# A change to a kernel

A Trainium2 kernel in raw Bass for eight cores. Each change is traced through the code before it is run; then its result is given, and at the end why.

## The inputs

From the reference program:

~~~python
kernel_name = 'mk_sandwich_d1_jaxref_1024_d296aa'
def setup_inputs(seed: int = 0):
    np.random.seed(seed)
    _w = jnp.asarray
    def _L0_attn_setup():
        import jax, jax.numpy as jnp
        import numpy as np
        D = 1024
        H = 16
        S = 2048
        B = 2
        LN_EPS = 1e-05
        key = jax.random.key(seed)
        ks = jax.random.split(key, 8)
        x = jax.random.normal(ks[0], (B, S, D), dtype=jnp.float32)
        W_w = jax.random.normal(ks[1], (3 * D, D), dtype=jnp.float32) * 0.02
        W_b = jnp.zeros((3 * D,), dtype=jnp.float32)
        proj_w = jax.random.normal(ks[2], (D, D), dtype=jnp.float32) * 0.02
        proj_b = jnp.zeros((D,), dtype=jnp.float32)
        ln_g = jnp.ones((D,), dtype=jnp.float32)
        ln_b = jnp.zeros((D,), dtype=jnp.float32)
        rpb = jax.random.normal(ks[3], (2 * S - 1, H), dtype=jnp.float32)
        return {'x': x, 'W_w': W_w, 'W_b': W_b, 'proj_w': proj_w, 'proj_b': proj_b, 'ln_g': ln_g, 'ln_b': ln_b, 'rpb': rpb}
    _L0_attn_in = _L0_attn_setup()
    def _L0_ffn_setup():
        import jax, jax.numpy as jnp
        import numpy as np
        HIDDEN = 1024
        INNER = 4096
        def _weight_quant(w):
            scale = 1.0 / jnp.clip(jnp.mean(jnp.abs(w)), 1e-05)
            wq = jnp.clip(jnp.round(w * scale), -1.0, 1.0) / scale
            return w + jax.lax.stop_gradient(wq - w)
        def _act_quant(x):
            scale = 127.0 / jnp.clip(jnp.max(jnp.abs(x), axis=-1, keepdims=True), 1e-05)
            xq = jnp.clip(jnp.round(x * scale), -128.0, 127.0) / scale
            return x + jax.lax.stop_gradient(xq - x)
        def _bitlinear(x, w):
            return jnp.einsum('bsi,oi->bso', _act_quant(x), _weight_quant(w))
        key = jax.random.key(seed)
        k0, k1, k2, k3 = jax.random.split(key, 4)
        x = jax.random.normal(k0, (4, 2048, HIDDEN), dtype=jnp.float32)
        w_gate = jax.random.normal(k1, (INNER, HIDDEN), dtype=jnp.float32) / np.sqrt(HIDDEN)
        w_up = jax.random.normal(k2, (INNER, HIDDEN), dtype=jnp.float32) / np.sqrt(HIDDEN)
        w_down = jax.random.normal(k3, (HIDDEN, INNER), dtype=jnp.float32) / np.sqrt(INNER)
        return {'x': x, 'w_gate': w_gate, 'w_up': w_up, 'w_down': w_down}
    _L0_ffn_in = _L0_ffn_setup()
    _d = {
        "L0_attn_x": _L0_attn_in["x"],
        "L0_attn_W_w": _L0_attn_in["W_w"],
        "L0_attn_W_b": _L0_attn_in["W_b"],
        "L0_attn_proj_w": _L0_attn_in["proj_w"],
        "L0_attn_proj_b": _L0_attn_in["proj_b"],
        "L0_attn_ln_g": _L0_attn_in["ln_g"],
        "L0_attn_ln_b": _L0_attn_in["ln_b"],
        "L0_attn_rpb": _L0_attn_in["rpb"],
        "L0_ffn_w_gate": _L0_ffn_in["w_gate"],
        "L0_ffn_w_up": _L0_ffn_in["w_up"],
        "L0_ffn_w_down": _L0_ffn_in["w_down"],
    }
    _x0 = _d["L0_attn_x"]
    _d["L0_attn_x"] = jax.random.normal(jax.random.fold_in(jax.random.key(seed), 1), (8, 2048, 1024), dtype=_x0.dtype)
    del _x0
    return _d
~~~

## The kernel

This version passes the check below. Parts that the changes do not touch are left out, as marked.

~~~python
import numpy as np
from contextlib import ExitStack
import concourse.bass as bass
import concourse.mybir as mybir
from concourse.ap import AP
from concourse.bass_utils import run_bass_kernel_spmd
from concourse.alu_op_type import AluOpType
F32 = mybir.dt.float32
BF16 = mybir.dt.bfloat16
F8 = mybir.dt.float8e4
I32 = mybir.dt.int32
AF = mybir.ActivationFunctionType
AX = mybir.AxisListType
OP = AluOpType
D = 1024
H = 16
INNER = 4096
S = 2048
NT = S // 128
NP = H // 2
R = 2 * S - 1
NEG = -1.0e30
GROUPS = [(hp, qd, kt) for hp in range(NP) for qd in range(4) for kt in range(4 * qd + 4)]
NG = len(GROUPS)
PER_PAIR = NG // NP
LAG = 2
def first_of_quarter(gg):
    return GROUPS[gg][2] == 0
def last_of_quarter(gg):
    return GROUPS[gg][2] == 4 * GROUPS[gg][1] + 3
def quarter_of(gg):
    return GROUPS[gg][0] * 4 + GROUPS[gg][1]
def end_of_quarter(q):
    return PER_PAIR * (q // 4) + (4, 12, 24, 40)[q % 4]
def columns(gg):
    _, qd, kt = GROUPS[gg]
    j = max(0, kt - 4 * qd)
# ... lines 38 to 44 stand in the diff
def units_by(gg):
    return U_EARLY + (NU - U_EARLY) * _COLS[gg + 1] // _COLS[NG]
def group_of_unit(u):
    return min(gg for gg in range(NG) if units_by(gg) > u)
def small_uses():
    order, at = [], {}
    for f in range(4):
        order += [("q", 0, f), ("k", 0, f)]
    ready = {m: group_of_unit(32 * (UNITS.index(("sum", m)) + 1) - 1) + 4 for m in range(3)}
    for gg in range(NG):
        if last_of_quarter(gg):
            hp, qd, _ = GROUPS[gg]
            at[gg] = len(order)
# ... lines 58 to 64 stand in the diff
    return order, at
SMALL, SMALL_AT = small_uses()
def small_index(kind, a, b):
    return SMALL.index((kind, a, b))
class Own:
    def __init__(self, sem):
        self.sem = sem
        self.n = 0
    def inc(self, ins):
        self.n += 1
        ins.then_inc(self.sem, 1)
    def wait(self, E):
        E.wait_ge(self.sem, self.n)
def build():
    nc = bass.Bass("TRN2", target_bir_lowering=False)
# ... lines 80 to 86 stand in the diff
    projb_row = din("projb_row", [1, D])
    lng_row = din("lng_row", [1, D])
    lnb_row = din("lnb_row", [1, D])
    rpbmt = din("rpbmt", [H * R])
    wgT = din("wgT", [D, INNER])
# ... lines 92 to 98 stand in the diff
    wu_dram = nc.dram_tensor("wu_q", [D, INNER], F8, kind="Internal").ap()
    wd_dram = nc.dram_tensor("wd_q", [INNER, D], F8, kind="Internal").ap()
    st = ExitStack()
    with st:
        def sem(nm):
            return st.enter_context(nc.semaphore(nm))
# ... lines 105 to 118 stand in the diff
                                                 sem("v_mv2"), sem("p_rs2"))
        v_x1, v_mv3, p_rs3, v_sx, a_xi, v_xq = (sem("v_x1"), sem("v_mv3"), sem("p_rs3"), sem("v_sx"),
                                                sem("a_xi"), sem("v_xq"))
        t_tr, a_tr = sem("t_tr"), sem("a_tr")
        t_gu, a_silu, v_prod, v_sg, a_gi, v_gq = (sem("t_gu"), sem("a_silu"), sem("v_prod"), sem("v_sg"),
                                                  sem("a_gi"), sem("v_gq"))
        v_mvo, p_rso, a_o, p_fin, s_out = sem("v_mvo"), sem("p_rso"), sem("a_o"), sem("p_fin"), sem("s_out")
        place, offset = {}, {}
        def region(start, parts):
            for nm, shape, dt, size in parts:
                n = size * int(np.prod(shape[1:]))
                start = (start + 31) // 32 * 32
                place[nm] = nc.alloc_sbuf_tensor_at(nm, shape, dt, offset=start)
                offset[nm] = start
# ... lines 133 to 139 stand in the diff
            ("wsum", [128, 3], F32, 4), ("mw", [128, 3], F32, 4), ("th", [128, 3], F32, 4), ("nth", [128, 3], F32, 4),
            ("mv1", [128, 2], F32, 4), ("rs1", [128, 1], F32, 4), ("mv2", [128, 2], F32, 4), ("rs2", [128, 1], F32, 4),
# ... lines 142 to 145 left out
        e1 = region(e0, [("oT", [128, NP, S], BF16, 2), ("wproj_bf", [128, 8, D], BF16, 2)])
        e2 = region(e1, [("wg_sb", [128, 8, INNER], F8, 1)])
# ... lines 148 to 157 stand in the diff
                         ("x1b", [128, 3, D], F32, 4), ("xq_tm", [128, D], BF16, 2), ("xq_fm", [128, 2, 8, 128], BF16, 2),
                         ("gu", [128, INNER], F32, 4), ("g_act", [128, 2, 512], BF16, 2), ("gq_tm", [128, 2, D], BF16, 2),
                         ("gq_fm", [128, 32, 128], BF16, 2), ("ob", [128, D], F32, 4),
# ... lines 161 to 164 left out
        (id_bf, j_bf, ones_bf, ones_f, wb_sb, wbq_sb, neghalf, mask_sb) = (place[n] for n in (
            "id_bf", "j_bf", "ones_bf", "ones_f", "wb_sb", "wbq_sb", "neghalf", "mask_sb"))
        (mvx, rsx, nbx, st6, wacc, wsum, mw, th, nth) = (place[n] for n in (
            "mvx", "rsx", "nbx", "st6", "wacc", "wsum", "mw", "th", "nth"))
        (mv1, rs1, mv2, rs2, mv3, rs3, c2, sx, rsg, rsu) = (place[n] for n in (
            "mv1", "rs1", "mv2", "rs2", "mv3", "rs3", "c2", "sx", "rsg", "rsu"))
        (mx, mg, sg, rsd, mvo, rso, bo, to) = (place[n] for n in ("mx", "mg", "sg", "rsd", "mvo", "rso", "bo", "to"))
        (oT, wproj_bf, wg_sb, x_sb, wv_bf, xn_fm, wu_sb, v_sb, k_sb, w2) = (place[n] for n in (
            "oT", "wproj_bf", "wg_sb", "x_sb", "wv_bf", "xn_fm", "wu_sb", "v_sb", "k_sb", "w2"))
        (p_sb, wqk_bf, osb, rec, chunk, c1, stage, xn_bf, bv_bc) = (place[n] for n in (
            "p_sb", "wqk_bf", "osb", "rec", "chunk", "c1", "stage", "xn_bf", "bv_bc"))
# ... lines 176 to 180 left out
        with ExitStack() as m:
            ps_v = [psum(m, f"ps_v{i}", [128, D]) for i in range(2)]
            ps_tr = [psum(m, f"ps_tr{i}", [128, D], BF16) for i in range(2)]
            ps_sm = [psum(m, f"ps_sm{i}", [128, 512]) for i in range(2)]
        with ExitStack() as m:
            ps_s = [psum(m, f"ps_s{i}", [128, 2, 512]) for i in range(2)]
            ps_o = psum(m, "ps_o", [128, 512])
            ps_den = psum(m, "ps_den", [128, 512])
        with ExitStack() as m:
            ps_g = [psum(m, f"ps_g{i}", [128, 512]) for i in range(2)]
            ps_u = [psum(m, f"ps_u{i}", [128, 512]) for i in range(2)]
            ps_dn = psum(m, "ps_dn", [128, D])
            ps_pj = psum(m, "ps_pj", [128, 512])
# ... lines 194 to 199 stand in the diff
            return u - 128
        def row_block(mat, i):
            if mat == 2:
# ... lines 203 to 208 left out
        def sync_program(E):
            for t in range(4):
                E.dma_start(out=x_sb[:, t, :], in_=x_in[t * 128:(t + 1) * 128, :]).then_inc(l_x[t], 16)
            E.dma_start(out=wb_sb[:], in_=wb_pc).then_inc(l_const, 16)
            E.dma_start(out=mask_sb[:], in_=mask_in).then_inc(l_const, 16)
            E.dma_start(out=bv_bc[:], in_=AP(wbv_row.tensor, 0, [[0, 128], [1, D]])).then_inc(l_bv, 16)
# ... lines 215 to 258 stand in the diff
            E.dma_start(out=b_bc[:], in_=AP(lnb_row.tensor, 0, [[0, 128], [1, D]])).then_inc(l_bc, 16)
            def load_down(pi):
# ... lines 261 to 284 left out
            store_out(NT - 1)
            E.wait_ge(s_out, 16 * NT)
# ... lines 287 to 308 stand in the diff
                own.inc(E.tensor_scalar(rsx[:, t:t + 1], mvx[:, t, 1:2], 1e-5, None, OP.add))
                own.wait(E)
                own.inc(E.tensor_tensor(rsx[:, t:t + 1], rsx[:, t:t + 1], neghalf[:], OP.pow))
                own.wait(E)
# ... lines 313 to 330 stand in the diff
                own.wait(E)
                E.tensor_tensor(rs[:], rs[:], neghalf[:], OP.pow).then_inc(done, 1)
            def rstd_out(t):
                E.wait_ge(v_mvo, t + 1)
                own.inc(E.tensor_tensor(to[:], mvo[:, 1:2], rsd[:, t:t + 1], OP.mult))
                own.wait(E)
                own.inc(E.tensor_tensor(to[:], to[:], rsd[:, t:t + 1], OP.mult))
                own.wait(E)
                own.inc(E.tensor_scalar(to[:], to[:], 1e-5, None, OP.add))
                own.wait(E)
                own.inc(E.tensor_tensor(to[:], to[:], neghalf[:], OP.pow))
                own.wait(E)
                own.inc(E.tensor_tensor(rso[:], to[:], rsd[:, t:t + 1], OP.mult))
                own.wait(E)
                own.inc(E.tensor_tensor(to[:], mvo[:, 0:1], rso[:], OP.mult))
                own.wait(E)
                E.tensor_tensor(bo[:], c2[:, t:t + 1], to[:], OP.subtract).then_inc(p_rso, 1)
            def add_residual(t):
                E.wait_ge(a_o, t + 1)
                E.tensor_tensor(ob[:], ob[:], x1b[:, t % 3, :], OP.add).then_inc(p_fin, 1)
            def add_bias(t):
                if t < NT:
                    E.wait_ge(a_xpb, t + 1)
                    E.tensor_tensor(yb[:], yb[:], pb_bc[:], OP.add).then_inc(p_xpb, 1)
            E.wait_ge(l_bc, 48)
            add_bias(0)
            for t in range(-1, NT + 2):
# ... lines 358 to 360 left out
                if t + 1 < NT:
                    rstd(t + 1, mv1, rs1, v_mv1, p_rs1)
                    rstd(t + 1, mv2, rs2, v_mv2, p_rs2)
# ... lines 364 to 370 stand in the diff
                if t >= 2:
                    E.wait_ge(a_xtr, t - 1)
                for c in range(8):
                    mm = E.transpose(ps_tr[t % 2][:, c * 128:(c + 1) * 128], xn_bf[:, t % 2, c * 128:(c + 1) * 128], id_bf[:])
                mm.then_inc(t_xtr, 1)
            def values(t):
                if t == 0:
                    E.wait_ge(l_wv, 16 * 8)
# ... lines 379 to 381 left out
                for kc in range(8):
                    for fh in range(2):
                        mm = E.matmul(ps_v[t % 2][:, fh * 512:(fh + 1) * 512], xn_fm[:, kc, t * 128:(t + 1) * 128],
                                      wv_bf[:, kc, fh * 512:(fh + 1) * 512], start=(kc == 0), stop=(kc == 7))
                mm.then_inc(t_v, 1)
# ... lines 387 to 402 stand in the diff
                transpose_x(t)
                if t >= 4 and t % 4 == 0:
# ... lines 405 to 412 left out
            def scores(gg):
                hp, qd, kt = GROUPS[gg]
                n, j = columns(gg)
                q0 = qd * 512 + j
                b0 = q0 - kt * 128
                if gg < 2:
                    E.wait_ge(v_v, NT)
# ... lines 420 to 434 stand in the diff
                quarter = quarter_of(gg)
                E.wait_ge(a_exp, gg + 1)
                if kt == 0:
                    if quarter == 0:
# ... lines 439 to 453 stand in the diff
                if gg >= LAG:
                    weigh_values(gg - LAG)
                    if last_of_quarter(gg - LAG):
                        for n in SMALL_AT[gg - LAG]:
                            small(n)
            def project(t, fh):
# ... lines 460 to 462 left out
                for hp in range(NP):
                    mm = E.matmul(ps_pj[:], oT[:, hp, t * 128:(t + 1) * 128], wproj_bf[:, hp, fh * 512:(fh + 1) * 512],
                                  start=(hp == 0), stop=(hp == NP - 1))
                mm.then_inc(t_pj, 1)
            def transpose_xq(t):
                E.wait_ge(v_xq, t + 1)
                E.wait_ge(a_tr, place_xq(t))
                for c in range(8):
                    mm = E.transpose(ps_t3[:, c * 128:(c + 1) * 128], xq_tm[:, c * 128:(c + 1) * 128], id_bf[:])
                mm.then_inc(t_tr, 1)
            def transpose_gu(t, j):
                E.wait_ge(v_gq, 4 * t + j + 1)
                E.wait_ge(a_tr, place_gu(t, j))
                for c in range(8):
                    mm = E.transpose(ps_t3[:, c * 128:(c + 1) * 128], gq_tm[:, j % 2, c * 128:(c + 1) * 128], id_bf[:])
                mm.then_inc(t_tr, 1)
            def gate_up(t, k):
# ... lines 480 to 488 left out
                for kc in range(8):
                    mm = E.matmul(ps_u[k % 2][:], xq_fm[:, t % 2, kc, :], wu_sb[:, kc, k * 512:(k + 1) * 512],
                                  start=(kc == 0), stop=(kc == 7))
                mm.then_inc(t_gu, 1)
            def down(t, i):
# ... lines 494 to 498 left out
                for kc in range(4 * i, 4 * i + 4):
                    for fh in range(2):
                        mm = E.matmul(ps_dn[:, fh * 512:(fh + 1) * 512], gq_fm[:, kc, :],
                                      wd_sb[:, pi % 4, kc - 4 * i, fh * 512:(fh + 1) * 512],
# ... lines 503 to 510 stand in the diff
            E.wait_ge(l_wu, 32)
# ... lines 512 to 518 stand in the diff
                        gate_up(t, k)
# ... lines 520 to 528 left out
        def vector_program(E):
            own = Own(v_own)
            E.memset(ones_f[:], 1.0)
            E.memset(ones_bf[:], 1.0).then_inc(v_set, 1)
            def stats_x(t):
# ... lines 534 to 536 left out
                own.wait(E)
                E.bn_aggr(mvx[:, t, :], st6[:, t % 2, :]).then_inc(v_mvx, 1)
            def norm_x(t):
# ... lines 540 to 542 left out
                E.tensor_scalar(xn_bf[:, t % 2, :], x_sb[:, t % 4, :], mvx[:, t, 0:1], rsx[:, t:t + 1],
                                OP.subtract, OP.mult).then_inc(v_xn, 1)
            def keep_values(t):
                E.wait_ge(t_v, t + 1)
# ... lines 547 to 596 stand in the diff
                    stats_x(t + 1)
# ... lines 598 to 644 stand in the diff
                if fh == 0:
                    E.wait_ge(p_xpb, t + 1)
                E.tensor_tensor(yb[:, cols], ps_pj[:], yb[:, cols], OP.add).then_inc(v_y, 1)
            def row_stats(of, mv, done):
                E.bn_stats(st6[:, 0, 0:6], of[:, 0:512])
                own.inc(E.bn_stats(st6[:, 0, 6:12], of[:, 512:1024]))
                own.wait(E)
# ... lines 652 to 655 left out
            def norm_y(t):
                E.wait_ge(p_rs1, t + 1)
                own.inc(E.scalar_tensor_tensor(yb[:], yb[:], mv1[:, 0:1], g_bc[:], OP.subtract, OP.mult))
                own.wait(E)
                own.inc(E.scalar_tensor_tensor(yb[:], yb[:], rs1[:], b_bc[:], OP.mult, OP.add))
                own.wait(E)
                row_stats(yb, mv2, v_mv2)
            def residual(t):
# ... lines 664 to 668 left out
                E.scalar_tensor_tensor(x1b[:, t % 3, :], yb[:], rs2[:], xr[:], OP.mult, OP.add).then_inc(v_x1, 1)
                E.wait_ge(v_x1, t + 1)
                row_stats(x1b[:, t % 3, :], mv3, v_mv3)
            def scale_x1(t):
# ... lines 673 to 675 left out
                own.wait(E)
                own.inc(E.reduce_max(s1, yb[:], axis=AX.X, apply_absolute_value=True))
                own.wait(E)
                own.inc(E.tensor_scalar(s1, s1, 1e-5, None, OP.max))
                own.wait(E)
                E.scalar_tensor_tensor(rsg[:, t:t + 1], s1, 1.0 / 127.0, mw[:, 0:1], OP.mult, OP.mult)
                own.inc(E.scalar_tensor_tensor(rsu[:, t:t + 1], s1, 1.0 / 127.0, mw[:, 1:2], OP.mult, OP.mult))
                own.wait(E)
                own.inc(E.reciprocal(s1, s1))
                own.wait(E)
                E.tensor_scalar(s1, s1, 127.0, None, OP.mult).then_inc(v_sx, 1)
# ... lines 687 to 691 left out
            def product(t, k):
# ... lines 693 to 695 left out
                E.tensor_tensor(gu[:, k * 512:(k + 1) * 512], g_act[:, k % 2, :], ps_u[k % 2][:], OP.mult).then_inc(v_prod, 1)
# ... lines 697 to 701 left out
            def scale_gu(t):
                own.wait(E)
                own.inc(E.reduce_max(mg[:, 0:1], mx[:, t % 2, :], axis=AX.X))
                own.wait(E)
                own.inc(E.tensor_scalar(mg[:, 1:2], mg[:, 0:1], rsu[:, t:t + 1], 1e-5, OP.mult, OP.max))
                own.wait(E)
                E.scalar_tensor_tensor(rsd[:, t:t + 1], mg[:, 1:2], 1.0 / 127.0, mw[:, 2:3], OP.mult, OP.mult)
                own.inc(E.reciprocal(mg[:, 0:1], mg[:, 1:2]))
                own.wait(E)
                E.scalar_tensor_tensor(sg[:, t:t + 1], mg[:, 0:1], 127.0, rsu[:, t:t + 1], OP.mult, OP.mult).then_inc(v_sg, 1)
# ... lines 712 to 731 left out
            for t in range(NT + 2):
# ... lines 733 to 769 left out
                if t < NT:
# ... lines 771 to 773 left out
                    round_gu(t, 0)
# ... lines 775 to 802 stand in the diff
                E.wait_ge(l_xr, 16 * (t + 1))
                if t:
                    E.wait_ge(v_xq, t)
                E.activation(yb[:], xr[:], AF.Identity, bias=nbx[:, t:t + 1], scale=rsx[:, t:t + 1]).then_inc(a_xpb, 1)
            def integers_x(t):
                E.wait_ge(v_sx, t + 1)
                E.activation(yb_i[:], yb[:], AF.Identity, scale=sx[:, t:t + 1]).then_inc(a_xi, 1)
# ... lines 810 to 821 left out
            def silu(t, k):
# ... lines 823 to 826 left out
                E.activation(g_act[:, k % 2, :], ps_g[k % 2][:], AF.Silu, scale=rsg[:, t:t + 1]).then_inc(a_silu, 1)
            def integers_gu(t, j):
                if j == 0:
                    E.wait_ge(v_sg, t + 1)
                cols = slice(j * 1024, (j + 1) * 1024)
                E.activation(gu_i[:, cols], gu[:, cols], AF.Identity, scale=sg[:, t:t + 1]).then_inc(a_gi, 1)
            def scale_out(t):
# ... lines 834 to 836 left out
                E.activation(ob[:], ps_dn[:], AF.Identity, bias=bo[:], scale=rso[:]).then_inc(a_o, 1)
# ... lines 838 to 862 left out
        with nc.Block() as block:
            @block.tensor
            def _(E):
                tensor_program(E)
            @block.vector
            def _(E):
                vector_program(E)
            @block.scalar
            def _(E):
                scalar_program(E)
            @block.gpsimd
            def _(E):
                gpsimd_program(E)
            @block.sync
            def _(E):
# ... lines 878 to 880 left out
def _host_inputs(L0_attn_W_w, L0_attn_W_b, L0_attn_proj_w, L0_attn_proj_b,
                 L0_attn_ln_g, L0_attn_ln_b, L0_attn_rpb,
                 L0_ffn_w_gate, L0_ffn_w_up, L0_ffn_w_down):
    f = np.asarray
    Ww = f(L0_attn_W_w, dtype=np.float32)
# ... lines 886 to 892 stand in the diff
        "projb_row": np.ascontiguousarray(f(L0_attn_proj_b, dtype=np.float32).reshape(1, 1024)),
        "lng_row": np.ascontiguousarray(f(L0_attn_ln_g, dtype=np.float32).reshape(1, 1024)),
        "lnb_row": np.ascontiguousarray(f(L0_attn_ln_b, dtype=np.float32).reshape(1, 1024)),
        "rpbmt": np.ascontiguousarray(rpb[::-1, :].T).reshape(-1),
        "wgT": np.ascontiguousarray(f(L0_ffn_w_gate, dtype=np.float32).T),
# ... lines 898 to 906 stand in the diff
           L0_attn_ln_g, L0_attn_ln_b, L0_attn_rpb, L0_ffn_w_gate, L0_ffn_w_up,
           L0_ffn_w_down):
    x = np.asarray(L0_attn_x, dtype=np.float32)
# ... lines 910 to 923 left out
~~~

## The check

Each version is built for the chip and then run in the instruction-level simulator with its race detector on. The run must end, and the outputs must be finite and agree with the reference within bounds. A version can fail by a data race, a semaphore race, a deadlock, NaN or inf, wrong values, a read of memory that it has not written, or a refusal by the build. The simulator fills memory that was never written with NaN and refuses most reads of bytes that still belong to an earlier tile.

## Change 1, to the kernel above

~~~diff
--- before.py
+++ after.py
@@ -38,7 +38,7 @@
     return 512 - 128 * j, 128 * j
 UNITS = [("sum", 0), ("sum", 1), ("sum", 2), ("quant", 0), ("quant", 1), ("quant", 2)]
 NU = 32 * len(UNITS)
-U_EARLY = 8
+U_EARLY = 10
 _COLS = [0]
 for _g in range(NG):
     _COLS.append(_COLS[-1] + columns(_g)[0])
@@ -58,7 +58,7 @@
             if hp + 1 < NP:
                 order += [("q", hp + 1, qd), ("k", hp + 1, qd)]
             for m in range(3):
-                if m in ready and gg >= ready[m]:
+                if m in ready and gg >= ready[m] + 8:
                     order.append(("mean", m, 0))
                     del ready[m]
             at[gg] = range(at[gg], len(order))
@@ -80,7 +80,8 @@
     def din(name, shape):
         return nc.dram_tensor(name, shape, F32, kind="ExternalInput").ap()
     x_in = din("x", [S, D])
-    wqkvT = din("wqkvT", [D, 3 * D])
+    wqk = din("wqk", [NP, 128, 2 * D])
+    wvT = din("wvT", [D, D])
     wb_pc = din("wb_pc", [128, 24])
     wbv_row = din("wbv_row", [1, D])
     wprojT = din("wprojT", [D, D])
@@ -92,7 +93,7 @@
     wuT = din("wuT", [D, INNER])
     wdT = din("wdT", [INNER, D])
     id_in = din("id_in", [128, 128])
-    j_in = din("j_in", [128, 128])
+    j_in = din("j_in", [128, 64])
     mask_in = din("mask_in", [128, 128])
     out = nc.dram_tensor("out", [S, D], F32, kind="ExternalOutput").ap()
     rpb_dram = nc.dram_tensor("rpb_bf", [H * R], BF16, kind="Internal").ap()
@@ -105,14 +106,15 @@
         def sems(nm, n):
             return [sem(nm + str(i)) for i in range(n)]
         v_own, a_own, p_own = sem("v_own"), sem("a_own"), sem("p_own")
-        l_const, l_constp, v_set, l_bv, l_rpb = sem("l_const"), sem("l_constp"), sem("v_set"), sem("l_bv"), sem("l_rpb")
+        l_const, l_id, l_j, v_set, l_bv, l_rpb = (sem("l_const"), sem("l_id"), sem("l_j"), sem("v_set"), sem("l_bv"),
+                                                  sem("l_rpb"))
         l_x, v_mvx, p_rsx, v_xn = sems("l_x", 4), sem("v_mvx"), sem("p_rsx"), sem("v_xn")
         t_xtr, a_xtr, l_wv, t_v, v_v = sem("t_xtr"), sem("a_xtr"), sem("l_wv"), sem("t_v"), sem("v_v")
-        l_wqk, t_sm, v_sm = sem("l_wqk"), sem("t_sm"), sem("v_sm")
-        l_w2, v_w2 = sems("l_w2", 2), sem("v_w2")
-        t_s, a_exp, t_pv, a_ln, a_rec, v_osb, v_o = (sem("t_s"), sem("a_exp"), sem("t_pv"), sem("a_ln"),
-                                                     sem("a_rec"), sem("v_osb"), sem("v_o"))
-        l_ch, v_wu, v_wsum, s_st = sems("l_ch", 3), sem("v_wu"), sem("v_wsum"), sems("s_st", 4)
+        l_wqk, t_sm, a_sm, v_mean = sems("l_wqk", 2), sem("t_sm"), sem("a_sm"), sem("v_mean")
+        l_w2, p_w2 = sems("l_w2", 2), sem("p_w2")
+        t_s, a_exp, t_pv, a_ln, a_rec, a_osb, p_o = (sem("t_s"), sem("a_exp"), sem("t_pv"), sem("a_ln"),
+                                                     sem("a_rec"), sem("a_osb"), sem("p_o"))
+        l_ch, v_wu, v_wsum, v_c1, s_st = sems("l_ch", 4), sem("v_wu"), sem("v_wsum"), sem("v_c1"), sems("s_st", 2)
         l_wp, l_wu, l_wd, t_wd = sem("l_wp"), sem("l_wu"), sems("l_wd", 4), sem("t_wd")
         l_bc, l_xr, a_xpb, p_xpb = sem("l_bc"), sem("l_xr"), sem("a_xpb"), sem("p_xpb")
         t_pj, v_y, v_mv1, p_rs1, v_mv2, p_rs2 = (sem("t_pj"), sem("v_y"), sem("v_mv1"), sem("p_rs1"),
@@ -133,7 +135,7 @@
                 start += n
             return start
         e0 = region(16512, [
-            ("id_bf", [128, 128], BF16, 2), ("j_bf", [128, 128], BF16, 2), ("ones_bf", [128, 64], BF16, 2),
+            ("id_bf", [128, 128], BF16, 2), ("j_bf", [128, 64], BF16, 2), ("ones_bf", [128, 64], BF16, 2),
             ("ones_f", [128, 128], F32, 4), ("wb_sb", [128, 24], F32, 4), ("wbq_sb", [128, 8], F32, 4),
             ("neghalf", [128, 1], F32, 4), ("mvx", [128, NT, 2], F32, 4), ("rsx", [128, NT], F32, 4),
             ("nbx", [128, NT], F32, 4), ("st6", [128, 2, 12], F32, 4), ("wacc", [128, 3, 32], F32, 4),
@@ -148,10 +150,10 @@
         region(e1, [("x_sb", [128, 4, D], F32, 4), ("wv_bf", [128, 8, D], BF16, 2)])
         e3 = region(e2, [("xn_fm", [128, 8, S], BF16, 2)])
         region(e2, [("wu_sb", [128, 8, INNER], F8, 1)])
-        e4 = region(e3, [("v_sb", [128, NT, D], BF16, 2), ("k_sb", [128, 2, S], BF16, 2), ("w2", [128, 2, 2, S], BF16, 2)])
-        e5 = region(e4, [("p_sb", [128, 4, 2, 512], BF16, 2), ("wqk_bf", [128, 2, 8, 128], BF16, 2),
-                         ("osb", [128, 512], F32, 4), ("rec", [128, 512], F32, 4), ("chunk", [128, 3, D], F32, 4),
-                         ("c1", [128, D], BF16, 2), ("stage", [128, 4, D], F8, 1)])
+        e4 = region(e3, [("v_sb", [128, NT, D], BF16, 2), ("k_sb", [128, 2, S], BF16, 2), ("w2", [128, 2, S + 64], BF16, 2)])
+        e5 = region(e4, [("p_sb", [128, 3, 2, 512], BF16, 2), ("osb", [128, 512], F32, 4),
+                         ("rec", [128, 512], F32, 4), ("wqk_bf", [128, 2, 2, 8, 128], BF16, 2), ("chunk", [128, 4, D], F32, 4),
+                         ("c1", [128, 2, D], BF16, 2), ("stage", [128, 2, D], F8, 1)])
         region(e4, [("xn_bf", [128, 2, D], BF16, 2), ("bv_bc", [128, D], F32, 4)])
         e6 = region(e5, [("mask_sb", [128, 128], F32, 4)])
         e7 = region(e3, [("wd_sb", [128, 4, 4, D], F8, 1), ("xr", [128, D], F32, 4), ("yb", [128, D], F32, 4),
@@ -194,6 +196,11 @@
             ps_t3 = psum(m, "ps_t3", [128, D], BF16)
         NSMALL = len(SMALL)
         LAST_QK = max(n for n in range(NSMALL) if SMALL[n][0] != "mean")
+        def small_taken(E, n):
+            if SMALL[n][0] == "mean":
+                E.wait_ge(v_mean, sum(1 for i in range(n + 1) if SMALL[i][0] == "mean"))
+            else:
+                E.wait_ge(a_sm, sum(1 for i in range(n + 1) if SMALL[i][0] != "mean"))
         def unit(u):
             return UNITS[u // 32] + (u % 32,)
         def staged(u):
@@ -215,44 +222,43 @@
             def load_block(u):
                 _, mat, i = unit(u)
                 at, step = row_block(mat, i)
-                if u >= 3:
-                    E.wait_ge(v_wu, u - 2)
-                E.dma_start(out=chunk[:, u % 3, :], in_=AP((wgT, wuT, wdT)[mat].tensor, at, [[step, 128], [1, 1024]])
-                            ).then_inc(l_ch[u % 3], 16)
+                if u >= 4:
+                    E.wait_ge(v_wu, u - 3)
+                E.dma_start(out=chunk[:, u % 4, :], in_=AP((wgT, wuT, wdT)[mat].tensor, at, [[step, 128], [1, 1024]])
+                            ).then_inc(l_ch[u % 4], 16)
             for t in range(4, NT):
                 E.wait_ge(v_xn, t - 3)
                 E.dma_start(out=x_sb[:, t % 4, :], in_=x_in[t * 128:(t + 1) * 128, :]).then_inc(l_x[t % 4], 16)
-                if 6 <= t <= 8:
-                    load_block(t - 6)
+                load_block(t - 4)
             def store_block(u):
                 _, mat, i = unit(u)
                 at, step = row_block(mat, i)
                 k = staged(u)
                 E.wait_ge(v_wu, u + 1)
                 E.dma_start(out=AP((None, wu_dram, wd_dram)[mat].tensor, at, [[step, 128], [1, 1024]]),
-                            in_=stage[:, k % 4, :]).then_inc(s_st[k % 4], 16)
+                            in_=stage[:, k % 2, :]).then_inc(s_st[k % 2], 16)
             def load_up():
                 E.wait_ge(t_sm, LAST_QK + 1)
-                for i in range(4):
-                    E.wait_ge(s_st[i], 16 * 8)
+                for i in range(2):
+                    E.wait_ge(s_st[i], 16 * 16)
                 for i in range(2):
                     E.dma_start(out=wu_sb[:, 4 * i:4 * i + 4, :],
                                 in_=AP(wu_dram.tensor, i * 512 * INNER, [[INNER, 128], [128 * INNER, 4], [1, INNER]])
                                 ).then_inc(l_wu, 16)
             up_at = max(160, min(u for u in range(NU) if u >= U_EARLY and group_of_unit(u) >= PER_PAIR * (NP - 1) + LAG))
             for u in range(NU):
-                if u >= 3:
+                if u >= NT - 4:
                     load_block(u)
-                if u - 3 >= 128:
-                    store_block(u - 3)
+                if u - 4 >= 128:
+                    store_block(u - 4)
                 if u == up_at:
                     load_up()
-            for u in range(NU - 3, NU):
+            for u in range(NU - 4, NU):
                 store_block(u)
             E.wait_ge(t_pv, NG)
-            E.wait_ge(v_o, 4 * NP)
-            for i in range(4):
-                E.wait_ge(s_st[i], 16 * 16)
+            E.wait_ge(p_o, 4 * NP)
+            for i in range(2):
+                E.wait_ge(s_st[i], 16 * 32)
             E.dma_start(out=xr[:], in_=x_in[0:128, :]).then_inc(l_xr, 16)
             E.dma_start(out=pb_bc[:], in_=AP(projb_row.tensor, 0, [[0, 128], [1, D]])).then_inc(l_bc, 16)
             E.dma_start(out=g_bc[:], in_=AP(lng_row.tensor, 0, [[0, 128], [1, D]])).then_inc(l_bc, 16)
@@ -287,22 +293,25 @@
         def gpsimd_program(E):
             own = Own(p_own)
             def load_qk(hp):
-                for s in range(2):
-                    E.dma_start(out=wqk_bf[:, s, :, :],
-                                in_=AP(wqkvT.tensor, s * D + hp * 128, [[3 * D, 128], [128 * 3 * D, 8], [1, 128]])
-                                ).then_inc(l_wqk, 16)
+                E.dma_start(out=wqk_bf[:, hp % 2, :, :, :].rearrange("p a b c -> p (a b c)"), in_=wqk[hp, :, :]
+                            ).then_inc(l_wqk[hp % 2], 16)
             def load_bias(hp):
                 for s in range(2):
-                    E.dma_start(out=w2[:, hp % 2, s, :],
-                                in_=AP(rpb_dram.tensor, (2 * hp + s) * R + S - 128, [[1, 128], [1, S]])
+                    E.dma_start(out=w2[64 * s:64 * s + 64, hp % 2, :],
+                                in_=AP(rpb_dram.tensor, (2 * hp + s) * R + S - 128, [[1, 64], [1, S + 64]])
                                 ).then_inc(l_w2[hp % 2], 16)
-            E.dma_start(out=id_bf[:], in_=id_in).then_inc(l_constp, 16)
+            def mask_bias(hp):
+                E.wait_ge(l_w2[hp % 2], 32 * (hp // 2 + 1))
+                if hp == 0:
+                    E.wait_ge(l_const, 32)
+                E.tensor_tensor(w2[:, hp % 2, 0:128], w2[:, hp % 2, 0:128], mask_sb[:], OP.add).then_inc(p_w2, 1)
+            E.dma_start(out=id_bf[:], in_=id_in).then_inc(l_id, 16)
             load_qk(0)
             for kc in range(8):
-                E.dma_start(out=wv_bf[:, kc, :], in_=AP(wqkvT.tensor, kc * 128 * 3 * D + 2 * D, [[3 * D, 128], [1, D]])
-                            ).then_inc(l_wv, 16)
-            E.dma_start(out=j_bf[:], in_=j_in).then_inc(l_constp, 16)
+                E.dma_start(out=wv_bf[:, kc, :], in_=wvT[kc * 128:(kc + 1) * 128, :]).then_inc(l_wv, 16)
+            E.dma_start(out=j_bf[:], in_=j_in).then_inc(l_j, 16)
             E.dma_start(out=rpb_dram, in_=rpbmt).then_inc(l_rpb, 16)
+            load_qk(1)
             E.memset(neghalf[:], -0.5)
             for t in range(NT):
                 E.wait_ge(v_mvx, t + 1)
@@ -313,18 +322,30 @@
                 own.inc(E.tensor_scalar(nbx[:, t:t + 1], mvx[:, t, 0:1], -1.0, None, OP.mult))
                 own.wait(E)
                 E.tensor_tensor(nbx[:, t:t + 1], nbx[:, t:t + 1], rsx[:, t:t + 1], OP.mult).then_inc(p_rsx, 1)
+            def normalize(quarter):
+                hp, qd = divmod(quarter, 4)
+                E.wait_ge(a_osb, quarter + 1)
+                E.wait_ge(a_rec, quarter + 1)
+                E.tensor_tensor(oT[:, hp, qd * 512:(qd + 1) * 512], osb[:], rec[:], OP.mult).then_inc(p_o, 1)
             E.wait_ge(l_rpb, 16)
             load_bias(0)
             load_bias(1)
-            for hp in range(1, NP):
-                E.wait_ge(t_sm, small_index("k", hp - 1, 3) + 1)
-                load_qk(hp)
-                if hp + 1 < NP:
-                    E.wait_ge(t_s, PER_PAIR * hp)
-                    load_bias(hp + 1)
-                if hp == 1:
-                    E.dma_start(out=wproj_bf[:], in_=AP(wprojT.tensor, 0, [[D, 128], [128 * D, 8], [1, D]])
-                                ).then_inc(l_wp, 16)
+            mask_bias(0)
+            mask_bias(1)
+            E.wait_ge(t_sm, small_index("k", 0, 3) + 1)
+            load_qk(2)
+            E.dma_start(out=wproj_bf[:], in_=AP(wprojT.tensor, 0, [[D, 128], [128 * D, 8], [1, D]])).then_inc(l_wp, 16)
+            for hp in range(NP):
+                for qd in range(4):
+                    normalize(4 * hp + qd)
+                    if qd == 1 and hp >= 1 and hp + 1 < NP:
+                        mask_bias(hp + 1)
+                if hp + 2 < NP:
+                    E.wait_ge(t_s, PER_PAIR * (hp + 1))
+                    load_bias(hp + 2)
+                if hp + 3 < NP:
+                    E.wait_ge(t_sm, small_index("k", hp + 1, 3) + 1)
+                    load_qk(hp + 3)
             def rstd(n, mv, rs, got, done):
                 E.wait_ge(got, n + 1)
                 own.inc(E.tensor_scalar(rs[:], mv[:, 1:2], 1e-5, None, OP.add))
@@ -364,7 +385,7 @@
                     rstd(t + 1, mv3, rs3, v_mv3, p_rs3)
                     add_bias(t + 2)
         def tensor_program(E):
-            E.wait_ge(l_constp, 32)
+            E.wait_ge(l_id, 16)
             E.wait_ge(v_set, 1)
             def transpose_x(t):
                 E.wait_ge(v_xn, t + 1)
@@ -387,16 +408,16 @@
             def small(n):
                 kind, a, f = SMALL[n]
                 if n >= 2:
-                    E.wait_ge(v_sm, n - 1)
+                    small_taken(E, n - 2)
                 if kind == "mean":
                     E.wait_ge(v_wsum, a + 1)
                     E.matmul(ps_sm[n % 2][:, 0:1], ones_f[:], wsum[:, a:a + 1], start=True, stop=True).then_inc(t_sm, 1)
                     return
                 if a == 0:
                     E.wait_ge(a_xtr, 4 * f + 4)
-                E.wait_ge(l_wqk, 32 * (a + 1))
+                E.wait_ge(l_wqk[a % 2], 16 * (a // 2 + 1))
                 for kc in range(8):
-                    mm = E.matmul(ps_sm[n % 2][:], wqk_bf[:, "qk".index(kind), kc, :],
+                    mm = E.matmul(ps_sm[n % 2][:], wqk_bf[:, a % 2, "qk".index(kind), kc, :],
                                   xn_fm[:, kc, f * 512:(f + 1) * 512], start=(kc == 0), stop=(kc == 7))
                 mm.then_inc(t_sm, 1)
             for t in range(NT):
@@ -420,15 +441,21 @@
                 else:
                     E.wait_ge(a_exp, gg - 1)
                 if first_of_quarter(gg):
-                    E.wait_ge(v_sm, small_index("k", hp, qd) + 1)
+                    small_taken(E, small_index("k", hp, qd))
                     if qd == 0:
-                        E.wait_ge(v_w2, hp + 1)
-                for s in range(2):
-                    E.matmul(ps_s[gg % 2][:, s, 0:n], k_sb[64 * s:64 * s + 64, hp % 2, kt * 128:(kt + 1) * 128],
-                             oT[64 * s:64 * s + 64, hp, q0:q0 + n], start=True, stop=False)
-                for s in range(2):
-                    mm = E.matmul(ps_s[gg % 2][:, s, 0:n], j_bf[:], w2[:, hp % 2, s, b0:b0 + n], start=False, stop=True)
-                mm.then_inc(t_s, 1)
+                        E.wait_ge(p_w2, hp + 1)
+                def dots(s, start):
+                    return E.matmul(ps_s[gg % 2][:, s, 0:n], k_sb[64 * s:64 * s + 64, hp % 2, kt * 128:(kt + 1) * 128],
+                                    oT[64 * s:64 * s + 64, hp, q0:q0 + n], start=start, stop=not start)
+                def bias(s, start):
+                    for c in range(2):
+                        E.matmul(ps_s[gg % 2][64 * c:64 * c + 64, s, 0:n], j_bf[64 * s:64 * s + 64, :],
+                                 w2[64 * s:64 * s + 64, hp % 2, b0 + 64 - 64 * c:b0 + 64 - 64 * c + n],
+                                 start=start, stop=not start)
+                dots(0, True)
+                bias(1, True)
+                bias(0, False)
+                dots(1, False).then_inc(t_s, 1)
             def weigh_values(gg):
                 hp, qd, kt = GROUPS[gg]
                 n, j = columns(gg)
@@ -439,15 +466,16 @@
                         E.wait_ge(a_xtr, NT)
                     else:
                         E.wait_ge(a_ln, quarter)
-                        E.wait_ge(v_osb, quarter)
+                        E.wait_ge(a_osb, quarter)
                 first, last = kt == 0, kt == 4 * qd + 3
                 for s in range(2):
                     E.matmul(ps_o[64 * s:64 * s + 64, j:512], v_sb[:, kt, hp * 128 + 64 * s:hp * 128 + 64 * s + 64],
-                             p_sb[:, gg % 4, s, 0:n], start=first, stop=last)
+                             p_sb[:, gg % 3, s, 0:n], start=first, stop=last)
                 for s in range(2):
-                    mm = E.matmul(ps_den[64 * s:64 * s + 64, j:512], ones_bf[:], p_sb[:, gg % 4, s, 0:n],
+                    mm = E.matmul(ps_den[64 * s:64 * s + 64, j:512], ones_bf[:], p_sb[:, gg % 3, s, 0:n],
                                   start=first, stop=last)
                 mm.then_inc(t_pv, 1)
+            E.wait_ge(l_j, 16)
             for gg in range(NG + LAG):
                 if gg < NG:
                     scores(gg)
@@ -503,8 +531,9 @@
                                       start=(kc == 0), stop=(kc == 31))
                 mm.then_inc(t_wd, 1)
             E.wait_ge(l_wp, 16)
-            E.wait_ge(v_o, 4 * NP)
-            E.wait_ge(v_sm, NSMALL)
+            E.wait_ge(p_o, 4 * NP)
+            for n in range(NSMALL - 2, NSMALL):
+                small_taken(E, n)
             project(0, 0)
             project(0, 1)
             transpose_xq(0)
@@ -512,7 +541,7 @@
             E.wait_ge(v_wu, NU)
             E.wait_ge(a_exp, NG)
             E.wait_ge(a_ln, 4 * NP)
-            E.wait_ge(v_osb, 4 * NP)
+            E.wait_ge(a_osb, 4 * NP)
             for t in range(NT + 1):
                 for k in range(8):
                     if t < NT:
@@ -547,50 +576,54 @@
                 if t == 0:
                     E.wait_ge(l_bv, 16)
                 E.tensor_tensor(v_sb[:, t, :], ps_v[t % 2][:], bv_bc[:], OP.add).then_inc(v_v, 1)
-            def keep_small(n):
-                kind, a, f = SMALL[n]
+            def mean_of(mat):
+                n = small_index("mean", mat, 0)
                 E.wait_ge(t_sm, n + 1)
-                if kind == "mean":
-                    own.inc(E.tensor_scalar(mw[:, a:a + 1], ps_sm[n % 2][:, 0:1], 1.0 / float(D * INNER), 1e-5,
-                                            OP.mult, OP.max))
-                    own.wait(E)
-                    E.tensor_scalar(th[:, a:a + 1], mw[:, a:a + 1], 0.5, None, OP.mult)
-                    own.inc(E.tensor_scalar(nth[:, a:a + 1], mw[:, a:a + 1], -0.5, None, OP.mult))
-                    own.wait(E)
-                    E.wait_ge(v_sm, n)
-                    E.tensor_scalar(mg[:, 0:1], mw[:, a:a + 1], 1.0, None, OP.mult).then_inc(v_sm, 1)
-                    return
-                cols = slice(f * 512, (f + 1) * 512)
-                if kind == "q":
-                    E.tensor_scalar(oT[:, a, cols], ps_sm[n % 2][:], 1.0 / 32.0, wbq_sb[:, a:a + 1],
-                                    OP.mult, OP.add).then_inc(v_sm, 1)
-                else:
-                    if a >= 2:
-                        E.wait_ge(t_s, PER_PAIR * (a - 1))
-                    E.tensor_scalar(k_sb[:, a % 2, cols], ps_sm[n % 2][:], wb_sb[:, 8 + a:9 + a], None, OP.add
-                                    ).then_inc(v_sm, 1)
-            def weight_unit(u):
-                kind, mat, i = unit(u)
-                E.wait_ge(l_ch[u % 3], 16 * (u // 3 + 1))
-                if kind == "sum":
-                    E.tensor_reduce(wacc[:, mat, i:i + 1], chunk[:, u % 3, :], AX.X, OP.add,
-                                    apply_absolute_value=True).then_inc(v_wu, 1)
-                    if i == 31:
-                        E.wait_ge(v_wu, u + 1)
-                        E.tensor_reduce(wsum[:, mat:mat + 1], wacc[:, mat, :], AX.X, OP.add).then_inc(v_wsum, 1)
-                    return
-                own.inc(E.tensor_scalar(c1[:], chunk[:, u % 3, :], nth[:, mat:mat + 1], None, OP.is_lt))
-                own.wait(E)
+                own.inc(E.tensor_scalar(mw[:, mat:mat + 1], ps_sm[n % 2][:, 0:1], 1.0 / float(D * INNER), 1e-5,
+                                        OP.mult, OP.max))
+                own.wait(E)
+                E.tensor_scalar(th[:, mat:mat + 1], mw[:, mat:mat + 1], 0.5, None, OP.mult)
+                E.tensor_scalar(nth[:, mat:mat + 1], mw[:, mat:mat + 1], -0.5, None, OP.mult).then_inc(v_mean, 1)
+                E.wait_ge(v_mean, mat + 1)
+            def sum_block(u):
+                _, mat, i = unit(u)
+                E.wait_ge(l_ch[u % 4], 16 * (u // 4 + 1))
+                E.tensor_reduce(wacc[:, mat, i:i + 1], chunk[:, u % 4, :], AX.X, OP.add,
+                                apply_absolute_value=True).then_inc(v_wu, 1)
+                if i == 31:
+                    E.wait_ge(v_wu, u + 1)
+                    E.tensor_reduce(wsum[:, mat:mat + 1], wacc[:, mat, :], AX.X, OP.add).then_inc(v_wsum, 1)
+            def below(u):
+                _, mat, i = unit(u)
+                k = u - 96
+                if i == 0:
+                    mean_of(mat)
+                E.wait_ge(l_ch[u % 4], 16 * (u // 4 + 1))
+                if k >= 2:
+                    E.wait_ge(v_wu, u - 1)
+                E.tensor_scalar(c1[:, k % 2, :], chunk[:, u % 4, :], nth[:, mat:mat + 1], None, OP.is_lt).then_inc(v_c1, 1)
+            def ternary(u):
+                _, mat, i = unit(u)
+                k = u - 96
+                E.wait_ge(v_c1, k + 1)
                 if mat == 0:
                     dst = wg_sb[:, i // 4, (i % 4) * 1024:(i % 4) * 1024 + 1024]
                 else:
-                    k = staged(u)
-                    dst = stage[:, k % 4, :]
-                    if k >= 4:
-                        E.wait_ge(s_st[k % 4], 16 * (k // 4))
-                E.scalar_tensor_tensor(dst, chunk[:, u % 3, :], th[:, mat:mat + 1], c1[:], OP.is_gt, OP.subtract,
+                    j = staged(u)
+                    dst = stage[:, j % 2, :]
+                    if j >= 2:
+                        E.wait_ge(s_st[j % 2], 16 * (j // 2))
+                E.scalar_tensor_tensor(dst, chunk[:, u % 4, :], th[:, mat:mat + 1], c1[:, k % 2, :], OP.is_gt, OP.subtract,
                                        saturate=False).then_inc(v_wu, 1)
-                E.wait_ge(v_wu, u + 1)
+            def weight_unit(u):
+                if u < 96:
+                    sum_block(u)
+                    return
+                below(u)
+                if u > 96:
+                    ternary(u - 1)
+                if u == NU - 1:
+                    ternary(u)
             stats_x(0)
             for t in range(NT):
                 if t + 1 < NT:
@@ -598,47 +631,15 @@
                 norm_x(t)
                 if t == 0:
                     E.wait_ge(l_const, 32)
-                    E.tensor_scalar(wbq_sb[:], wb_sb[:, 0:8], 1.0 / 32.0, None, OP.mult)
-                if t >= 5 and t % 4 == 1:
-                    keep_small(2 * (t // 4 - 1))
-                    keep_small(2 * (t // 4 - 1) + 1)
+                    E.tensor_scalar(wbq_sb[:], wb_sb[:, 0:8], 1.0 / 32.0, None, OP.mult).then_inc(v_set, 1)
                 if t >= 5:
                     keep_values(t - 5)
                 if t >= NT - U_EARLY:
                     weight_unit(t - (NT - U_EARLY))
-            keep_small(6)
-            keep_small(7)
             for t in range(NT - 5, NT):
                 keep_values(t)
-            def bias_rows(hp):
-                E.wait_ge(l_w2[hp % 2], 32 * (hp // 2 + 1))
-                E.tensor_tensor(w2[:, hp % 2, 0, 0:128], w2[:, hp % 2, 0, 0:128], mask_sb[:], OP.add)
-                E.tensor_tensor(w2[:, hp % 2, 1, 0:128], w2[:, hp % 2, 1, 0:128], mask_sb[:], OP.add).then_inc(v_w2, 1)
-            def take_output(quarter):
-                E.wait_ge(t_pv, end_of_quarter(quarter))
-                if quarter:
-                    E.wait_ge(v_o, quarter)
-                E.tensor_copy(osb[:], ps_o[:]).then_inc(v_osb, 1)
-            def normalize(quarter):
-                hp, qd = divmod(quarter, 4)
-                E.wait_ge(v_osb, quarter + 1)
-                E.wait_ge(a_rec, quarter + 1)
-                E.tensor_tensor(oT[:, hp, qd * 512:(qd + 1) * 512], osb[:], rec[:], OP.mult).then_inc(v_o, 1)
-            bias_rows(0)
-            units_done = U_EARLY
-            for gg in range(NG + LAG):
-                if gg >= LAG and last_of_quarter(gg - LAG):
-                    quarter = quarter_of(gg - LAG)
-                    take_output(quarter)
-                    for n in SMALL_AT[gg - LAG]:
-                        keep_small(n)
-                    normalize(quarter)
-                    if quarter % 4 == 1 and quarter // 4 + 1 < NP:
-                        bias_rows(quarter // 4 + 1)
-                if gg < NG:
-                    for u in range(units_done, units_by(gg)):
-                        weight_unit(u)
-                    units_done = max(units_done, units_by(gg))
+            for u in range(U_EARLY, NU):
+                weight_unit(u)
             def add_proj(t, fh):
                 cols = slice(fh * 512, (fh + 1) * 512)
                 E.wait_ge(t_pj, 2 * t + fh + 1)
@@ -775,28 +776,50 @@
                     round_gu(t, 1)
         def scalar_program(E):
             own = Own(a_own)
+            def keep_small(n):
+                kind, a, f = SMALL[n]
+                E.wait_ge(t_sm, n + 1)
+                cols = slice(f * 512, (f + 1) * 512)
+                if kind == "q":
+                    E.activation(oT[:, a, cols], ps_sm[n % 2][:], AF.Identity, bias=wbq_sb[:, a:a + 1], scale=1.0 / 32.0
+                                 ).then_inc(a_sm, 1)
+                elif kind == "k":
+                    if a >= 2:
+                        E.wait_ge(t_s, PER_PAIR * (a - 1))
+                    E.activation(k_sb[:, a % 2, cols], ps_sm[n % 2][:], AF.Identity, bias=wb_sb[:, 8 + a:9 + a], scale=1.0
+                                 ).then_inc(a_sm, 1)
             for t in range(NT):
                 E.wait_ge(t_xtr, t + 1)
                 E.activation(xn_fm[:, :, t * 128:(t + 1) * 128], ps_tr[t % 2][:].rearrange("p (a b) -> p a b", a=8),
                              AF.Identity, scale=1.0).then_inc(a_xtr, 1)
+                if t == 3:
+                    E.wait_ge(v_set, 2)
+                if t >= 4 and t % 4 == 0:
+                    keep_small(2 * (t // 4 - 1))
+                    keep_small(2 * (t // 4 - 1) + 1)
+            keep_small(6)
+            keep_small(7)
             def exp_scores(gg):
                 n, _ = columns(gg)
                 E.wait_ge(t_s, gg + 1)
-                if gg >= 4:
-                    E.wait_ge(t_pv, gg - 3)
-                E.activation(p_sb[:, gg % 4, :, 0:n], ps_s[gg % 2][:, :, 0:n], AF.Exp, scale=1.0).then_inc(a_exp, 1)
-            def reciprocal_sums(quarter):
+                if gg >= 3:
+                    E.wait_ge(t_pv, gg - 2)
+                E.activation(p_sb[:, gg % 3, :, 0:n], ps_s[gg % 2][:, :, 0:n], AF.Exp, scale=1.0).then_inc(a_exp, 1)
+            def take_output(quarter):
                 E.wait_ge(t_pv, end_of_quarter(quarter))
                 if quarter:
-                    E.wait_ge(v_o, quarter)
+                    E.wait_ge(p_o, quarter)
                 E.activation(rec[:], ps_den[:], AF.Ln, scale=1.0).then_inc(a_ln, 1)
+                E.activation(osb[:], ps_o[:], AF.Identity, scale=1.0).then_inc(a_osb, 1)
                 E.wait_ge(a_ln, quarter + 1)
                 E.activation(rec[:], rec[:], AF.Exp, scale=-1.0).then_inc(a_rec, 1)
             for gg in range(NG + LAG):
                 if gg < NG:
                     exp_scores(gg)
                 if gg >= LAG and last_of_quarter(gg - LAG):
-                    reciprocal_sums(quarter_of(gg - LAG))
+                    take_output(quarter_of(gg - LAG))
+                    for n in SMALL_AT[gg - LAG]:
+                        keep_small(n)
             def norm_of_x(t):
                 if t >= NT:
                     return
@@ -886,7 +909,8 @@
     Wb = f(L0_attn_W_b, dtype=np.float32)
     rpb = f(L0_attn_rpb, dtype=np.float32)
     shared = {
-        "wqkvT": np.ascontiguousarray(Ww.T),
+        "wqk": np.ascontiguousarray(Ww[0:2048].reshape(2, 8, 128, 8, 128).transpose(1, 4, 0, 3, 2)).reshape(8, 128, 2048),
+        "wvT": np.ascontiguousarray(Ww[2048:3072].T),
         "wb_pc": np.ascontiguousarray(Wb.reshape(24, 128).T),
         "wbv_row": np.ascontiguousarray(Wb[2048:3072].reshape(1, 1024)),
         "wprojT": np.ascontiguousarray(f(L0_attn_proj_w, dtype=np.float32).T),
@@ -898,9 +922,9 @@
         "wuT": np.ascontiguousarray(f(L0_ffn_w_up, dtype=np.float32).T),
         "wdT": np.ascontiguousarray(f(L0_ffn_w_down, dtype=np.float32).T),
         "id_in": np.eye(128, dtype=np.float32),
-        "j_in": np.eye(128, dtype=np.float32)[::-1].copy(),
+        "j_in": np.concatenate([np.eye(64, dtype=np.float32)[::-1]] * 2, axis=0).copy(),
     }
-    m = np.arange(128)[:, None] + np.arange(128)[None, :]
+    m = np.arange(128)[:, None] % 64 + np.arange(128)[None, :]
     shared["mask_in"] = np.where(m <= 126, np.float32(NEG), np.float32(0.0))
     return shared
 def kernel(L0_attn_x, L0_attn_W_w, L0_attn_W_b, L0_attn_proj_w, L0_attn_proj_b,
~~~

### Trace

1. The diff in order.
 - `U_EARLY` 8→10; the mean matmuls move 8 groups later.
 - `wqkvT` is split into `wqk` and `wvT`; `j_in` becomes [128,64].
 - Semaphores: `l_id`/`l_j`, two `l_wqk`, `a_sm`, `v_mean`, `p_w2`, `a_osb`, `p_o`, `v_c1`, four `l_ch`, two `s_st`.
 - Layout: `w2` [128,2,S+64], `p_sb` 3 slots, `wqk_bf` doubled, `chunk` 4, `c1` 2, `stage` 2, `osb`/`rec` moved.
 - Sync: chunk and store loops re-indexed.
 - GpSimd: takes the masking and `normalize`.
 - TensorE: scores are rebuilt from 64-row tiles.
 - Vector: loses attention work; quantization is split into `below` and `ternary`.
 - Scalar: takes `keep_small` and `take_output`.
 - Host: new layouts for `wqk`, `j_in`, mask.

2. Space. `w2` goes 16384→8448, `p_sb` 8192→6144, `wqk_bf` 4096→8192, `chunk` 12288→16384, `c1` 2048→4096, `stage` 4096→2048. The net is -1792 bytes, and `j_bf` saves 128 more. No space question remains.

3. Aliases at e4. `xn_bf` (4096) and `bv_bc` (4096) cover bytes 0–8191. The new `p_sb` ends at 6144 and `osb` at 8192, so `rec` and `wqk_bf`, which is loaded early, lie outside. Could `osb` or slot 2 of `p_sb` overwrite a live `bv_bc`? Scores 0 and 1 do `E.wait_ge(v_v, NT)`, and `exp_scores` and `take_output` follow from `t_s` and `t_pv`. By then every `keep_values` has read `bv_bc`.

4. Late aliases from e3. `xr` and `yb` fall on `v_sb`; `gu` and later tiles, the bias rows among them, on `w2`, `p_sb`, `osb`, `rec`, `wqk_bf`, `chunk`, `c1`, `stage`. Part of that list is left out, so exact offsets are not claimed. Sync waits `t_pv` NG, `p_o` 32 and both `s_st` at 512 before `xr`. TensorE waits `p_o` before `project`, and `v_wu` NU, `a_exp`, `a_ln`, `a_osb` before the FFN loop. Every old reader named here has a wait.

5. Bias arithmetic. Row p of either half of `w2` holds rpb[S-128+p+x]. The reversed 64 identity sends output row r of half c to w2 row 63-r at column b0+64-64c+col, so the index is 63-r+b0+64-64c+col = 127-(64c+r)+b0+col. The old form gave 127-kk+b0+col, the same with kk=64c+r. The largest column is 1536+64+512 = 2112 = S+64. The largest DRAM offset within a head is S-128+63+2111 = 2S-2 = R-1, in bounds.

6. Mask. `m = arange%64 + column`, masked at most 126, so only x below 127 changes, and `mask_bias` adds over 0:128. At b0=0, half 0 reads from x=64 and half 1 from x=0: masked exactly when 127-kk+col ≤ 126, which is key after query. At b0=128 every x is at least 128. The values agree.

7. PSUM groups. The order is `dots(0, True)`, `bias(1, True)`, `bias(0, False)`, `dots(1, False)`. Does one start flag erase another's partial sum? Half 0 and half 1 are separate 2 KiB banks. In bank 1, c=0 starts quadrants 0–1 and c=1 quadrants 2–3. The Trainium skill, in the PSUM page, says the clear covers the bank times only the quadrants written, so the two starts are disjoint; `dots(1, False)` then adds on set bits over the same n columns.

8. Row tiles. The PSUM page also warns that different row tiles must not write one bank at the same time. Bank 0 receives only partitions 0–63 operands (`dots(0)`, `bias(0)`), bank 1 only 64–127. So adjacent instructions from different row tiles use different banks. `t_s` is on the last matmul only; the TensorE page states matmuls complete in program order, so that increment covers all six.

9. `w2` cycle. `load_bias(2)` waits `t_s` 40, and `mask_bias(2)` waits `l_w2[0]` 64, then increments `p_w2` to 3; scores 80 wait for 3. The last is `mask_bias(7)` at hp=6. `mask_bias(2)` sits after `normalize(5)`, which needs only pair 1. No circle.

10. `wqk_bf`. Pair 2 waits `l_wqk[0]` 32, and `load_qk(2)` follows `t_sm` 8. `load_qk(3)` follows k(1,3), issued at gg=41, needing only `p_w2` 2 and `p_o` 3 through scalar; both come earlier in GpSimd's order. On the host, transpose(1,4,0,3,2) gives [hp, p, s, kc, m], matching the tile.

11. Scalar `keep_small`. `wbq_sb` and `wb_sb` are reached by `v_set` 2, waited at t=3, after vector's `l_const` wait. `k_sb` for a=2 waits `t_s` 40, pair 0 finished. q is x/32+wb/32 as before. At t=4 scalar waits `t_sm` after its fifth `a_xtr`; TensorE's small 0 needs `a_xtr` 4. The lines that issue those smalls are partly left out.

12. `p_sb` with 3 slots: exp(gg) waits `t_pv` gg-2, so group gg-3 is read. TensorE issues weigh(gg-3) after scores(gg-1). Group 3 waits 1, group 319 waits 317. `osb` and `rec` are rewritten only after `p_o` reaches the quarter; the next quarter's `ps_o` waits `a_ln` and `a_osb`.

13. Chunk loop. Sync t=4..15 loads units 0..11, then 12 on. At t=8, unit 4 waits `v_wu` 1, done by vector at t=6, which needs x tile 7, already issued. At t=15, unit 11 waits 8, unit 7 at vector t=13, needing tile 14. General: load u needs `v_wu` u-3, that is ternary(u-4).

14. `c1` and `stage`. `below(u)` waits `v_wu` u-1, ternary(u-2) finished. ternary(130) waits `s_st[0]` 16, the store of 128, issued at sync u=132 after `load_block(132)` needing `v_wu` 129, which ternary(128) gave. Store j=32 cannot add to `s_st[0]` before 256 has been met, because its ternary waits for 256, so `load_up`'s wait is not met by a later store.

15. Does `load_up` block its own stores? At u=160 stores 157–159 would not be issued. `up_at`: _COLS[282] = 121856+896 of 139264, so units_by(281) = 10+182·0.8814 → 170. By then sync has stored through 166. Then it waits for the last q/k small; those need all means taken.

16. Means. Vector consumes mean 2 only at u=160, while TensorE's small n+2 waits `v_mean` 3. Vector reaches 160 with chunks below 170, so without `load_up`. Mean 2 is issued with the smalls after group 163, itself needing only `v_wsum` 3, from unit 95. TensorE may stall but is released. `small_taken` counts means and others separately, and both last `ps_sm` banks are waited for before `project`. `th` precedes `nth` on Vector's queue, and `v_mean` is waited for.

17. Operands. GpSimd touches `w2`, `mask_sb`, `osb`, `rec`, `oT`, all SBUF. Scalar reads PSUM and writes SBUF. The casting loads are issued from GpSimd; `rpb_dram`→`w2` is BF16 to BF16.

18. Weighing. No fault followed from any step. The riskiest new access is TensorE's small behind a mean that vector takes late; `up_at` = 170 closes it, since chunks through 169 are loaded without `load_up`. Next is the split accumulation, closed by starts on disjoint quadrants and one row tile per bank. Remaining doubt lies in the left-out lines. The forecast is a pass.

Verdict before the run: it passes the check (chance of passing: 80 in 100).

### Result

The version passed the check. It also gave the right result on a Trainium2 chip.

## Why change 1 passed

A near version failed with a data race:

~~~text
RaceCondition: Single-core race (core 0)
WRITE(bv_bc_95) without proper synchronization with prior op WRITE(wqk_bf_88) that updates l_wqk0 to 16, but this WRITE only waited on l_wqk0 >= 0. Both are SDMA packets (numbered per (queue, engine) ring, over the whole run, in the order their producers registered them): prior is packets on SWDGE queue 0 (qPoolDynamic) engines 0,1,2,3,4,5,6,7,8,9,10,11,12,13,14,15 (#1 on engine 0); current is packets on HWDGE queue of SP (qSPDynamicHW) engines 0,1,2,3,4,5,6,7,8,9,10,11,12,13,14,15 (#6 on engine 0): different DMA queues, and nothing but a waited semaphore orders packets across queues. Remedy:  [cut]
[cut]
~~~

From that version to this one:

~~~diff
--- before.py
+++ after.py
@@ -152,6 +152,6 @@
         region(e2, [("wu_sb", [128, 8, INNER], F8, 1)])
         e4 = region(e3, [("v_sb", [128, NT, D], BF16, 2), ("k_sb", [128, 2, S], BF16, 2), ("w2", [128, 2, S + 64], BF16, 2)])
-        e5 = region(e4, [("p_sb", [128, 3, 2, 512], BF16, 2), ("wqk_bf", [128, 2, 2, 8, 128], BF16, 2),
-                         ("osb", [128, 512], F32, 4), ("rec", [128, 512], F32, 4), ("chunk", [128, 4, D], F32, 4),
+        e5 = region(e4, [("p_sb", [128, 3, 2, 512], BF16, 2), ("osb", [128, 512], F32, 4),
+                         ("rec", [128, 512], F32, 4), ("wqk_bf", [128, 2, 2, 8, 128], BF16, 2), ("chunk", [128, 4, D], F32, 4),
                          ("c1", [128, 2, D], BF16, 2), ("stage", [128, 2, D], F8, 1)])
         region(e4, [("xn_bf", [128, 2, D], BF16, 2), ("bv_bc", [128, D], F32, 4)])
@@ -230,6 +230,5 @@
                 E.wait_ge(v_xn, t - 3)
                 E.dma_start(out=x_sb[:, t % 4, :], in_=x_in[t * 128:(t + 1) * 128, :]).then_inc(l_x[t % 4], 16)
-                if 4 <= t <= 7:
-                    load_block(t - 4)
+                load_block(t - 4)
             def store_block(u):
                 _, mat, i = unit(u)
@@ -249,5 +248,5 @@
             up_at = max(160, min(u for u in range(NU) if u >= U_EARLY and group_of_unit(u) >= PER_PAIR * (NP - 1) + LAG))
             for u in range(NU):
-                if u >= 4:
+                if u >= NT - 4:
                     load_block(u)
                 if u - 4 >= 128:
~~~

The place where the near version was caught was the overlay at `e4`. `xn_bf` and `bv_bc` are placed there together with `p_sb` and what follows it. `xn_bf` takes bytes 0–4095 and `bv_bc` 4096–8191. `p_sb` with three slots takes 6144 bytes, so the next tile also lies under `bv_bc`.

In the near version that tile was `wqk_bf`, from 6144. GpSimd fills it early with `load_qk(0)`, while Sync loads `bv_bc` and waits for nothing on `l_wqk[0]`. Its slot 0 (6144–10239) shared 2048 bytes with `bv_bc`. The message names exactly this pair: WRITE(bv_bc) after WRITE(wqk_bf), "only waited on l_wqk0 >= 0", on two DMA queues. The rule is in the message, and the DMA page agrees: with no drain or barrier between them, only a waited completion semaphore orders two DMAs on different queues.

Here the order `("osb", ...)`, `("rec", ...)`, `("wqk_bf", ...)` puts `osb` at 6144–8191 and `wqk_bf` from 10240, clear of `bv_bc`. `osb` and slot 2 of `p_sb` do share its bytes, but are first written after `E.wait_ge(v_v, NT)` has let the scores begin, so every `keep_values` has read `bv_bc`.

The near version's other differing lines, which time the chunk loads, are not in the printed part of the message, but read from the code they held a second fault. There Sync loaded unit 4 only after its `t = 15` wait for `v_xn` 12, while Vector wants unit 4 at `t = 10`, before the `norm_x(11)` that gives that count: a deadlock. `load_block(t - 4)` at every `t` removes it; no run shown reports it. The chip run was right as well.

The trace in hindsight. The forecast was right. Step 3 decided it: it asks which tiles share `bv_bc`'s bytes and finds that `wqk_bf`, "which is loaded early", lies outside; the near run confirms that this was a live risk. Step 18 ranks the late mean and the split accumulation above it; no run shows either failing.

Step 10 is false in "needing only `p_w2` 2 and `p_o` 3". The small for k(1,3) follows quarter 3's weighing, which waits `a_osb` 3; `take_output(2)` waits `p_o` 2. It also needs `l_wqk[1]` at 16. The conclusion stands.

Step 1's "the mean matmuls move 8 groups later" is true only of the 8 added to `ready[m]`. Means are issued at the ends of quarters and `U_EARLY` moves `ready` as well, so mean 0 stays after group 51, mean 1 goes from 103 to 119 and mean 2 from 159 to 163. Step 13's "that is ternary(u-4)" holds from u = 100 on; before that the count comes from `sum_block(u-4)`. Step 16's "itself needing only `v_wsum` 3" is too narrow: `small` first does `small_taken(E, n - 2)`, here the wait on `a_sm` for q(5,0), which Scalar gives after that quarter's `take_output`.

The other recounted numbers hold: -1792 bytes, column 2112, offset 4094, `up_at` 170, group 163. Step 4, on late aliases, rested partly on left-out lines. The pass settles that for this check.

To carry over. When tiles in an overlaid region are resized or reordered, recompute byte ranges against every tile placed at the same start, and check that any early DMA into a shared range has a waited semaphore against the other tile's writes and reads.
